# A change to a kernel

A Trainium2 kernel in raw Bass. Each change is traced through the code before it is run; then its result is given, and at the end why.

## The inputs

From the reference program:

~~~python
kernel_name = 'mk_adj_ffn_d1_adj_r2_4d13cf'
~~~

The reference program's inputs, by name, type and shape:

~~~text
x: float32 [16, 512, 128]
adj: float32 [512, 512]
L0_gnn_alpha_train: float32 [512]
L0_gnn_w: float32 [128, 128]
L0_gnn_d: float32 [128]
L0_gnn_fc_in_w: float32 [128, 128]
L0_gnn_fc_in_b: float32 [128]
L0_ffn_router_w: float32 [8, 128]
L0_ffn_w1: float32 [8, 341, 128]
L0_ffn_w2: float32 [8, 128, 341]
L0_ffn_w3: float32 [8, 341, 128]
~~~

## The kernel

This version passes the check below. Parts that the changes do not touch are left out, as marked.

~~~python
from contextlib import ExitStack
from math import comb
import numpy as np
import concourse.bass as bass
from concourse import mybir
F32 = mybir.dt.float32
F16 = mybir.dt.float16
U32 = mybir.dt.uint32
I32 = mybir.dt.int32
ALU = mybir.AluOpType
ACT = mybir.ActivationFunctionType
AX = mybir.AxisListType.X
P = 128
D = 128
N = 512
NC = N // P
NB = 16
TOKENS = NB * N
# ... lines 19 to 21 left out
GB = 4
NG = NB // GB
GT = GB * NC
E = 8
HID = 341
HC = 3
SLOT = 256
CAP = TOKENS + SLOT
DUMMY = E * CAP
ROWS = DUMMY + SLOT
NTILES = (2 * TOKENS + E * (SLOT - 1)) // SLOT
NTAB = 80
UNROLL = 8
NY = 4
FIRST = 16
ROW = D + 1 + E
MOVED = 16 * 2 * GB
assert MOVED == 16 * E
# ... lines 40 to 44 left out
def p2(n):
    return float(2.0 ** n)
C_ID, C_IOM, C_EB, C_TOK, C_SCAN, C_BIN, C_TILE, C_ONE, C_END = np.cumsum(
    [0, P, E, E, GT, P, 9, NTAB, E]).tolist()
def shape_constants():
# ... lines 50 to 53 left out
    tt = np.arange(GT)
    c[:, C_TOK:C_TOK + GT] = ((tt % GB) * NC + tt // GB)[None] * P + np.arange(P)[:, None]
    c[:, C_SCAN:C_SCAN + P] = (np.arange(P) % GT != 0)[None]
# ... lines 57 to 63 left out
    pad = np.zeros((SLOT, ROW), np.uint32)
    pad[:, D] = TOKENS + np.arange(SLOT)
    return c, h, pad
def wait_apart(eng, sem, value, tiny):
    eng.wait_ge(sem, value)
    tiny()
class Steps:
    def __init__(self, eng, sem, index, per):
        self.eng, self.sem, self.base, self.per, self.n = eng, sem, index * per, per, 0
    def done(self, ins):
        self.n += 1
        return ins.then_inc(self.sem, 1)
    def wait(self):
        self.eng.wait_ge(self.sem, self.base + self.n)
    def wait_apart(self, tiny):
        wait_apart(self.eng, self.sem, self.base + self.n, tiny)
    def end(self):
        assert self.n == self.per, (self.n, self.per)
def gnn_moe_kernel(nc, x, adj, adj_t, alpha, w_t, d, fc_w, fc_b, router_t, w1_t, w3_t, w2_t, c32, c16, pad, out):
    with ExitStack() as ctx:
        def sb(name, shape, dt):
            return ctx.enter_context(nc.sbuf_tensor(name, shape, dt))
        def sem(name):
            return ctx.enter_context(nc.semaphore(name))
        slots = nc.dram_tensor("slots", (ROWS, ROW), U32, kind="Internal").ap()
        k32 = sb("k32", [P, C_END], F32)
        k16 = sb("k16", [P, 3 * P], F16)
        ident16, tri16, ones16 = k16[:, 0:P], k16[:, P:2 * P], k16[:, 2 * P:3 * P]
        ident32 = k32[:, C_ID:C_ID + P]
        X = sb("X", [P, (NB + 2) * NC, D], F32)
# ... lines 94 to 96 left out
        B = sb("B", [P, 3, 2, NC, N], F16)
        sigc = sb("sigc", [P, NC], F32)
        alfc = sb("alfc", [P, NC], F32)
        G16 = sb("G16", [P, 2, 3, 3, D], F16)
        W1 = sb("W1", [P, 2, E, HC * P], F16)
        W3 = sb("W3", [P, 2, E, HC * P], F16)
        W2 = sb("W2", [P, 2, E, HC, D], F16)
        wr32 = sb("wr32", [P, E], F32)
        wr16 = sb("wr16", [P, 2, E], F16)
# ... lines 106 to 112 stand in the diff
        Uf = sb("Uf", [P, 2, GB * D], F32)
        U = sb("U", [P, 2, NC, GB * D], F16)
        stats = sb("stats", [P, 2, NC, 6], F32)
        mv = sb("mv", [P, 2, NC, 2], F32)
        var = sb("var", [P, 2, NC], F32)
# ... lines 118 to 122 left out
        stats2 = sb("stats2", [P, NC, NC, 6], F32)
        mv2 = sb("mv2", [P, NC, NC, 2], F32)
        var2 = sb("var2", [P, NC, NC], F32)
        rstd2 = sb("rstd2", [P, NC, NC], F32)
        xn2 = sb("xn2", [P, 2, NC, D], F32)
# ... lines 128 to 135 stand in the diff
        u16 = sb("u16", [P, 2, NC, 9], F16)
        bt = sb("bt", [P, 9], F32)
        btT = sb("btT", [9, D], F32)
        bcol = sb("bcol", [P, 1], F32)
        dcol = sb("dcol", [P, 2], F32)
        mx = sb("mx", [P, GT], F32)
        dl = sb("dl", [P, GT, E], F32)
        ex = sb("ex", [P, GT, E], F32)
        ssum = sb("ssum", [P, GT], F32)
        key = sb("key", [P, GT, E], F32)
        first = sb("first", [P, GT], F32)
        oh = sb("oh", [P, 2, GT, E], F32)
        rest = sb("rest", [P, GT, E], F32)
        m2 = sb("m2", [P, GT], F32)
        den = sb("den", [P, GT], F32)
        rden = sb("rden", [P, GT], F32)
        M16 = sb("M16", [P, E, GT], F16)
        incl = sb("incl", [P, E, GT], F32)
        pos = sb("pos", [P, E, GT], F32)
# ... lines 155 to 160 stand in the diff
        cnt = sb("cnt", [P, 4, E], F32)
        cnti = sb("cnti", [P, 2, E], I32)
        padrow = sb("padrow", [P, E], I32)
        z1w = Z1[:].rearrange("p k b d -> p (k b d)")
        uw = U[:].rearrange("p h k n -> p (h k n)").bitcast(F32)
        Gf = z1w[:, 0:9 * D].rearrange("p (r i d) -> p r i d", r=3, i=3)
        sig = z1w[:, 9 * D:9 * D + N]
# ... lines 168 to 170 left out
        ut = xn2[0:9].rearrange("p a k d -> p (a k d)")[:, 0:N]
        ind = stage[:, 0:3 * NTAB * E].rearrange("p (a t e) -> p a t e", a=3, t=NTAB)
        tabf = stage[:, 3 * NTAB * E:3 * NTAB * E + 6 * NTAB].rearrange("p (a t) -> p a t", a=6)
        tabi = stage[:, 3 * NTAB * E + 6 * NTAB:3 * NTAB * E + (10 + NY) * NTAB].bitcast(I32).rearrange("p (a t) -> p a t", a=4 + NY)
        Bw = B[:].rearrange("p a b k n -> p (a b k n)")
        at = [0]
        def carve(words16, dt, pattern, **k):
            a = Bw[:, at[0]:at[0] + words16]
            at[0] += words16
            if dt != F16:
                a = a.bitcast(dt)
            return a.rearrange(pattern, **k)
        XS = carve(UNROLL * 2 * 2 * ROW, U32, "p (r a w) -> p r a w", r=UNROLL, a=2)
        XSh, XSf = XS.bitcast(F16), XS.bitcast(F32)
        XTf = carve(2 * 2 * SLOT, F16, "p (r h s) -> p r h s", r=2, h=2)
        sil = carve(2 * 2 * HC * SLOT, F32, "p (r c s) -> p r c s", r=2, c=HC)
        hf = xn2[:].rearrange("p a k d -> p (a k d)")[:, 0:HC * SLOT].rearrange("p (c s) -> p c s", c=HC)
        Hh = carve(2 * 2 * HC * SLOT, F16, "p (r h c s) -> p r h c s", r=2, h=2, c=HC)
        Y = xn[:].rearrange("p q (r a) d -> p (q r) a d", a=2)
        assert at[0] <= 3 * 2 * NC * N
        ps = ctx.enter_context(nc.psum_tensor("ps", [P, 8, 512], F32))
        psT = ps[:, 0, :].bitcast(F16).rearrange("p (h n) -> p h n", h=2)
        psR = ps[:, 7, :]
        S = {}
        def s(name):
# ... lines 196 to 203 stand in the diff
            def step(t, u):
                if not isinstance(t, int) or t + 2 < NTILES:
                    early(t + 2, (u + 2) % UNROLL)
                if not isinstance(t, int) or t + 1 < NTILES:
                    front(t + 1, (u + 1) % UNROLL)
# ... lines 209 to 215 left out
            with eng.Fori(UNROLL, whole * UNROLL, UNROLL) as t0:
# ... lines 217 to 222 left out
        def _(sp):
            sp.dma_start(k32[:], c32).then_inc(s("in_w"), 16)
            sp.dma_start(wt, w_t).then_inc(s("in_w"), 16)
            sp.dma_start(dcol[:, 0:1], d).then_inc(s("in_w"), 16)
            sp.dma_start(fcw, fc_w).then_inc(s("in_w"), 16)
            sp.dma_start(bcol[:], fc_b).then_inc(s("in_w"), 16)
            sp.dma_start(alf, alpha.to_broadcast([P, N])).then_inc(s("in_a"), 16)
            sp.dma_start(adjT, adj_t.rearrange("(k p) n -> p k n", p=P)).then_inc(s("in_a"), 16)
            sp.dma_start(X[:, 0:GT, :], x_rows[:, 0:GT, :]).then_inc(s("in_x"), 16)
            sp.dma_start(adjN, adj.rearrange("(k p) n -> p k n", p=P)).then_inc(s("in_n"), 16)
            with nc.allow_non_contiguous_dma(reason="512 numbers"):
                sp.dma_start(alfc[:], alpha.rearrange("a (k p) -> p (a k)", p=P)).then_inc(s("in_n"), 16)
            sp.dma_start(k16[:], c16).then_inc(s("pad_st"), 16)
            sp.dma_start(wr32[:], router_t).then_inc(s("in_c"), 16)
            for g in range(1, NG):
                sp.wait_ge(s("in_x"), 16 * g)
                sp.dma_start(X[:, g * GT:(g + 1) * GT, :], x_rows[:, g * GT:(g + 1) * GT, :]).then_inc(s("in_x"), 16)
            sp.wait_ge(s("a_split"), 2)
            sp.dma_start(stage[:, 0:E * HID], w1_t).then_inc(s("in_f"), 16)
            sp.wait_ge(s("f_split"), 1)
            sp.dma_start(stage[:, 0:E * HID], w3_t).then_inc(s("in_f"), 16)
            sp.wait_ge(s("f_split"), 2)
            for c in range(HC):
                n = min(P, HID - c * P)
                sp.dma_start(stage[0:n, c * E * D:(c + 1) * E * D], w2_t[c * P:c * P + n, :]).then_inc(s("in_f"), 16)
            with sp.Fori(0, NG) as g:
                sp.wait_ge(s("x2_steps"), NC * (g + 1))
                sp.dma_start(out_rows[:, bass.ds(g * GT, GT), :], X[:, bass.ds(g * GT, GT), :]).then_inc(s("out_st"), 16)
# ... lines 251 to 256 stand in the diff
                moved = sp.value_load(tabi[0:1, 3 + NY, col], min_val=(NG - 1) * MOVED, max_val=NG * MOVED)
                padded = sp.value_load(tabi[0:1, 2, col], min_val=16, max_val=16 + MOVED)
                if u_free is not None:
                    sp.wait_ge(s(f"added{u % NY}"), u_free)
                sp.wait_ge(s("pad_st"), padded)
                for q in range(NC):
                    sp.wait_ge(s(f"moved{q}"), moved)
                sp.dma_start(XS[:, u], slots[bass.ds(r, SLOT), :].rearrange("(p a) w -> p a w", a=2)).then_inc(s(f"xs{u}"), 16)
            for t in range(UNROLL):
                load_tile(slice(t, t + 1), t)
            with sp.Fori(1, NTILES // UNROLL) as i:
                for u in range(UNROLL):
                    load_tile(bass.ds(i * UNROLL + u, 1), u, FIRST + 32 * (UNROLL // NY * (i - 1) + u // NY + 1))
            for t in range(NTILES // UNROLL * UNROLL, NTILES):
                load_tile(slice(t, t + 1), t % UNROLL, FIRST + 32 * ((t - UNROLL) // NY + 1))
            for n in range(NY):
                sp.wait_ge(s(f"added{n}"), FIRST + 32 * ((NTILES + NY - 1 - n) // NY))
        @block.gpsimd
        def _(pool):
            tiny = lambda: nc.gpsimd.tensor_tensor(spare[:, 2:3], mhalf[:, 0:1], mhalf[:, 0:1], ALU.add).then_inc(s("tick"), 1)
            nc.gpsimd.memset(mhalf[:], -0.5).then_inc(s("mhalf"), 1)
            nc.gpsimd.memset(Uf[:, 0, :], 0.0).then_inc(s("zero_out"), 1)
            nc.gpsimd.memset(X[:, NB * NC:, :], 0.0).then_inc(s("zero_x"), 1)
            nc.gpsimd.memset(W1[:, :, :, HID:], 0.0)
            nc.gpsimd.memset(W3[:, :, :, HID:], 0.0)
            nc.gpsimd.memset(W2[:, :, :, HC - 1, :], 0.0).then_inc(s("zero_w"), 1)
            nc.gpsimd.memset(uall[:, :, 0:1], p2(SU)).then_inc(s("u0"), 1)
            pool.wait_ge(s("zero_out"), 1)
            for a in range(2):
                nc.gpsimd.dma_start(out[TOKENS + a * P:TOKENS + (a + 1) * P, :], Uf[:, 0, 0:D]).then_inc(s(f"added{a}"), 16)
                nc.gpsimd.dma_start(slots[DUMMY + a * P:DUMMY + (a + 1) * P, :], pad[a * P:(a + 1) * P, :]).then_inc(
                    s(f"added{2 + a}"), 16)
            pool.wait_ge(s("mhalf"), 1)
            def ln1_rstd(b, q):
                pool.wait_ge(s("var"), b + 1)
                nc.gpsimd.tensor_tensor(rstd[:, q], var[:, q], mhalf[:], ALU.pow).then_inc(s("pow1"), 1)
                pool.wait_ge(s("pow1"), b + 1)
                nc.gpsimd.tensor_tensor(shift[:, q], negm[:, q], rstd[:, q], ALU.mult).then_inc(s("rstd"), 1)
            def ln1_lo(b, q):
                pool.wait_ge(s("xn_hi"), b + 1)
# ... lines 297 to 308 stand in the diff
                pool.wait_ge(s("pow2"), NC * g + q + 1)
                nc.gpsimd.tensor_tensor(shift2[:, q], negm2[:, q], rstd2[:, q], ALU.mult).then_inc(s("rstd2"), 1)
            def bias_add(b):
                pool.wait_ge(s("xn_ready"), b + 1)
                nc.gpsimd.tensor_tensor(X[:, bass.ds(b * NC, NC), :], X[:, bass.ds(b * NC, NC), :], biasf[:],
                                        ALU.add).then_inc(s("x_bias"), 1)
# ... lines 315 to 318 left out
            def body(g, tail, moves):
                if moves:
                    route(g - 2)
                for j in range(GB):
                    b = g * GB + j
# ... lines 324 to 360 stand in the diff
                before = [pool.value_load(tabi[0:1, 3 + n, col], min_val=FIRST, max_val=32 * NTAB) for n in range(NY)]
                for n in range(NY):
                    pool.wait_ge(s(f"added{n}"), before[n])
                pool.wait_ge(s("tick"), NG + t)
                wait_apart(pool, s("y_ready"), t + 1, tiny)
                for a in range(2):
                    nc.gpsimd.indirect_dma_start(
                        out=out, out_offset=bass.IndirectOffsetOnAxis(ap=XS[:, u, a, D:D + 1], axis=0),
                        in_=Y[:, u % NY, a, :], in_offset=None, compute_op=ALU.add).then_inc(s(f"added{u % NY}"), 16)
            with pool.Fori(0, NTILES // UNROLL) as i:
                for u in range(UNROLL):
                    add_tile(i * UNROLL + u, u, bass.ds(i * UNROLL + u, 1))
# ... lines 373 to 375 left out
        def _(act):
            copy = lambda o, i, sc=1.0: nc.scalar.activation(o, i, ACT.Copy, scale=sc)
# ... lines 378 to 381 left out
            def ln1_norm(b, q):
                act.wait_ge(s("rstd"), b + 1)
                for c in range(NC):
                    row = X[:, b * NC + c, :] if isinstance(b, int) else X[:, bass.ds(b * NC + c, 1), :].rearrange("p a d -> p (a d)")
                    ins = nc.scalar.activation(xn[:, q, c], row, ACT.Identity, scale=rstd[:, q, c:c + 1], bias=shift[:, q, c:c + 1])
                ins.then_inc(s("xn_ready"), 1)
            def ln1_hi(b, q):
                act.wait_ge(s("xn_ready"), b + 1)
                copy(Xh[:, q, 0], xn[:, q]).then_inc(s("xn_hi"), 1)
# ... lines 391 to 393 left out
            copy(B[:, 0, 0], adjT).then_inc(s("a_hi"), 1)
            act.wait_ge(s("a_full"), 2)
            copy(An[:, 0], adjN).then_inc(s("a_hi"), 1)
            for j in (1, 2):
                for i in range(NC):
                    act.wait_ge(s("pow_done"), (j - 1) * NC + i + 1)
                    copy(B[:, j, 0, i], ps[:, 4 + i, :], p2(SA[j + 1] - SA[1] - SA[j])).then_inc(s("pow_hi"), 1)
            def xt_evac(b, q):
                act.wait_ge(s("xt_done"), b + 1)
                copy(XT[:, q], psT).then_inc(s("xt_ready"), 1)
            def v_hi(b, q, r):
                act.wait_ge(s("v_done"), 2 * b + r + 1)
                copy(V[:, q, 0, r], ps[:, 1 + r, :], p2(SV[r + 1] - SA[r + 1])).then_inc(s("v_hi"), 1)
            def z_hi(b, j, cs):
                for c in cs:
                    act.wait_ge(s("z_done"), NC * b + c + 1)
                    z = ps[:, 3 + c % 2, 0:3 * D]
                    copy(Z2[:, 0, c, j, :], z[:, 0:D], p2(-SZ))
                    copy(Z1[:, c, j, :], z[:, D:2 * D], p2(-SZ)).then_inc(s("z_hi"), 1)
            def u_hi(g):
                for i in range(NC):
                    act.wait_ge(s("u_full"), NC * g + i + 1)
                    copy(U[:, 0, i], Uf[:, i % 2]).then_inc(s("u_hi"), 1)
            def ln2_norm(g, q):
                rows = X[:, bass.ds(g * GT, GT), :].rearrange("p (b k) d -> p b k d", k=NC)[:, :, q, :]
# ... lines 419 to 421 left out
                for c in range(GB):
                    ins = nc.scalar.activation(xn2[:, q % 2, c], rows[:, c, :], ACT.Identity, scale=rstd2[:, q, c:c + 1],
                                               bias=shift2[:, q, c:c + 1])
                ins.then_inc(s("xn2_ready"), 1)
            def ln2_hi(g, q, moved):
# ... lines 427 to 433 stand in the diff
            def expo(g):
                act.wait_ge(s("dl_ready"), g + 1)
                nc.scalar.activation(ex[:], dl[:], ACT.Exp, scale=p2(-SW)).then_inc(s("ex_ready"), 1)
            def weights(k):
                if k < 2:
                    act.wait_ge(s("in_f"), 16 * (k + 1))
                    src = stage[:, 0:E * HID].rearrange("p (e h) -> p e h", e=E)
                    copy((W1, W3)[k][:, 0, :, 0:HID], src, p2(SW)).then_inc(s("f_hi"), 1)
                else:
                    act.wait_ge(s("in_f"), 16 * (2 + HC))
                    act.wait_ge(s("zero_w"), 1)
                    for c in range(HC):
                        n = min(P, HID - c * P)
                        src = stage[0:n, c * E * D:(c + 1) * E * D].rearrange("p (e d) -> p e d", e=E)
                        ins = copy(W2[0:n, 0, :, c, :], src, p2(SW))
                    ins.then_inc(s("f_hi"), 1)
            def body(g, tail, moved):
                for j in range(GB):
                    b = g * GB + j
# ... lines 453 to 459 left out
                    if tail and j == 2:
                        ln2_hi(g - 1, 2, moved)
# ... lines 462 to 474 left out
                    if tail and j == 1:
                        ln2_norm(g - 1, 0)
                        ln2_hi(g - 1, 0, moved)
                        ln2_norm(g - 1, 1)
                        ln2_hi(g - 1, 1, moved)
                    if tail and j == 2:
                        rt_evac(g - 1, 0)
                        rt_evac(g - 1, 1)
                        ln2_hi(g - 1, 3, moved)
                    if not tail and j < 3:
                        weights(j)
                z_hi(g * GB + 3, 3, range(NC))
            body(0, False, False)
            body(1, True, False)
            with act.Fori(2, NG) as g:
                body(g, True, True)
# ... lines 491 to 497 stand in the diff
            def xt(t, u):
                q = u % 2
                act.reg_load(expert[u], tabi[0:1, 1, t:t + 1] if isinstance(t, int) else tabi[0:1, 1, bass.ds(t, 1)])
                act.wait_ge(s("fx_done"), t + 1)
                copy(XTf[:, q], ps[:, 6, 0:SLOT].bitcast(F16).rearrange("p (h s) -> p h s", h=2)).then_inc(s("fx_ready"), 1)
            def silu(t, q):
                for c in range(HC):
                    act.wait_ge(s(f"h_done{c}"), t + 1)
                    nc.scalar.activation(sil[:, q, c], ps[:, HC * q + c, 0:SLOT], ACT.Silu,
                                         scale=p2(-SW)).then_inc(s(f"sil{c}"), 1)
            expert = [act.alloc_register(f"act_expert{u}") for u in range(UNROLL)]
            def y_out(t, u):
                e = act.snap(expert[u], min_val=0, max_val=E - 1)
                act.wait_ge(s("y_done"), t + 1)
                if not (isinstance(t, int) and t < NY):
                    act.wait_ge(s(f"added{u % NY}"), y_free(t, u))
                for a in range(2):
# ... lines 515 to 525 stand in the diff
            v = nc.vector
            tiny = lambda: v.tensor_copy(spare[:, 0:1], spare[:, 1:2])
            v.memset(spare[:, 0:2], 0.0).then_inc(s("spare"), 1)
            dve.wait_ge(s("spare"), 1)
            def ln_stats(rows, q, name, index, st, m, ne, va, out_sem):
# ... lines 531 to 533 left out
                for c in range(NC):
                    ins = v.bn_stats(st_[:, c, :], rows(c))
# ... lines 536 to 541 left out
                v.tensor_scalar(ne[:, q], m_[:, :, 0], -1.0, None, ALU.mult)
                v.tensor_scalar(va_, m_[:, :, 1], EPS, None, ALU.add).then_inc(s(out_sem), 1)
                steps.end()
            def ln1_stats(b, q):
                ln_stats(lambda c: X[:, b * NC + c, :] if isinstance(b, int) else X[:, bass.ds(b * NC + c, 1), :].rearrange("p a d -> p (a d)"),
# ... lines 547 to 550 left out
            v.tensor_scalar(idt, ident32, 1.0 - DT, None, ALU.mult)
            w.done(v.tensor_copy(Wp[:, 0], ident32))
            w.wait()
            v.tensor_scalar(wd, wt, dcol[:, 1:2], None, ALU.mult).then_inc(s("wd"), 1)
            dve.wait_ge(s("wp_done"), 1)
            v.scalar_tensor_tensor(Wp[:, 1], ps[:, 7, 0:D], DT, idt, ALU.mult, ALU.add).then_inc(s("wp"), 1)
# ... lines 557 to 572 left out
            v.scalar_tensor_tensor(adjT, adjT, DT * 0.5 * p2(SA[1]), sig.unsqueeze(1).to_broadcast([P, NC, N]),
                                   ALU.mult, ALU.mult).then_inc(s("a_full"), 1)
# ... lines 575 to 580 left out
            for k in range(NC):
                ins = v.tensor_scalar(adjN[:, k, :], adjN[:, k, :], sigc[:, k:k + 1], DT * 0.5 * p2(SA[1]), ALU.mult, ALU.mult)
# ... lines 583 to 588 left out
            w.done(v.tensor_scalar(wr16[:, 0], wr32[:], p2(SW), None, ALU.mult))
            w.wait()
            v.scalar_tensor_tensor(wr16[:, 1], wr32[:], p2(SW), wr16[:, 0], ALU.mult, ALU.subtract).then_inc(s("router"), 1)
            dve.wait_ge(s("fw_done"), 3)
            for p in range(9):
                i, r = divmod(8 - p, 3)
                ins = v.tensor_scalar(Gf[:, r, 2 - i], ps[:, 1 + p // 3, (p % 3) * D:(p % 3 + 1) * D],
                                      comb(STEPS, p) * p2(SZ - SV[r]), None, ALU.mult)
            ins.then_inc(s("g_psum"), 1)
            dve.wait_ge(s("g_psum"), 1)
            for p in range(STEPS):
                for j in range(STEPS - p):
                    i, r = divmod(j, 3)
                    ins = v.scalar_tensor_tensor(Gf[:, r, 2 - i], Wp[:, p], DT * comb(p + j, j) * p2(SZ - SV[r]),
                                                 Gf[:, r, 2 - i], ALU.mult, ALU.add)
# ... lines 604 to 608 left out
            for j in (1, 2):
                for i in range(NC):
                    dve.wait_ge(s("pow_hi"), (j - 1) * NC + i + 1)
                    v.scalar_tensor_tensor(B[:, j, 1, i], ps[:, 4 + i, :], p2(SA[j + 1] - SA[1] - SA[j]), B[:, j, 0, i],
                                           ALU.mult, ALU.subtract).then_inc(s("pow_split"), 1)
# ... lines 614 to 619 left out
            for r in range(2):
                ins = v.tensor_scalar(uall[:, :, r + 1:r + 2], ps[:, 0, 0:8].rearrange("p (i r) -> p i r", r=2)[:, :, r:r + 1],
                                      p2(SU - SA[r + 1]), None, ALU.mult)
# ... lines 623 to 625 left out
            for n in (1, 2):
                dve.wait_ge(s("us_done"), 1 + n)
                w.done(v.tensor_scalar(uall[:, :, 3 * n:3 * n + 3], ps[:, 0, 12 * n:12 * n + 12].rearrange("p (i r) -> p i r", r=3),
                                       p2(-SA[3]), None, ALU.mult))
# ... lines 630 to 633 left out
            v.tensor_tensor(bt[:], ps[:, 0, 64:73], k32[:, C_BIN:C_BIN + 9], ALU.mult).then_inc(s("ub"), 1)
            dve.wait_ge(s("ut_done"), 1)
            w.done(v.tensor_copy(ut, ps[0:9, 4, :]))
            v.tensor_copy(btT[:], ps[0:9, 5, 0:D]).then_inc(s("ub"), 1)
            dve.wait_ge(s("bias_done"), 1)
            v.tensor_copy(biasf[:], ps[:, 6, :].rearrange("p (k d) -> p k d", k=NC)).then_inc(s("bias"), 1)
            v.tensor_copy(run[:], k32[:, C_EB:C_EB + E]).then_inc(s("route"), 1)
            w.done(v.tensor_copy(tok[:], k32[:, C_TOK:C_TOK + GT]))
            w.wait()
            dve.wait_ge(s("zero_x"), 1)
            dve.wait_ge(s("zero_out"), 1)
            for a in range(2):
                dve.wait_ge(s(f"added{a}"), FIRST)
            def v_lo(b, q, r):
                dve.wait_ge(s("v_hi"), 2 * b + r + 1)
                v.scalar_tensor_tensor(V[:, q, 1, r], ps[:, 1 + r, :], p2(SV[r + 1] - SA[r + 1]), V[:, q, 0, r],
                                       ALU.mult, ALU.subtract).then_inc(s("v_split"), 1)
            def z_lo(b, j, cs):
                for c in cs:
                    if c == 0:
                        dve.wait_ge(s("x_bias"), b + 1)
                    dve.wait_ge(s("z_hi"), NC * b + c + 1)
                    z = ps[:, 3 + c % 2, 0:3 * D]
                    if isinstance(b, int):
                        row = X[:, b * NC + c, :]
                    else:
                        row = X[:, bass.ds(b * NC + c, 1), :].rearrange("p a d -> p (a d)")
                    v.scalar_tensor_tensor(row, z[:, 2 * D:3 * D], p2(-SZ), row, ALU.mult, ALU.add)
                    v.scalar_tensor_tensor(Z2[:, 1, c, j, :], z[:, 0:D], p2(-SZ), Z2[:, 0, c, j, :],
                                           ALU.mult, ALU.subtract).then_inc(s("z_split"), 1)
            def u_all(g):
# ... lines 665 to 667 left out
                for i in range(NC):
# ... lines 669 to 671 left out
                    v.scalar_tensor_tensor(Uf[:, i % 2], ps[:, 5 + i % 2, :], p2(-SA[3]), Z1[:, i].rearrange("p b d -> p (b d)"),
                                           ALU.mult, ALU.add).then_inc(s("u_full"), 1)
# ... lines 674 to 676 left out
            def x2_chunk(g, q):
                st = Steps(dve, s("x2_steps"), g * NC + q, 1)
                dve.wait_ge(s("s2_done"), 2 * NC * g + NC + q + 1)
                rows = X[:, bass.ds(g * GT, GT), :].rearrange("p (b k) d -> p b k d", k=NC)[:, :, q, :]
                st.done(v.scalar_tensor_tensor(rows, ps[:, 5 + q % 2, :].rearrange("p (b d) -> p b d", b=GB), p2(-SA[3]), rows,
                                               ALU.mult, ALU.add))
                st.wait()
                row = lambda c: rows[:, c, :]
# ... lines 685 to 691 stand in the diff
            wide = lambda a: a.unsqueeze(2).to_broadcast([P, GT, E])
            def first_choice(g):
                st = Steps(dve, s("first"), g, 4)
                dve.wait_ge(s("logits"), g + 1)
                st.done(v.tensor_reduce(mx[:], lg, AX, ALU.max))
                st.wait()
                v.tensor_tensor(dl[:], lg, wide(mx[:]), ALU.subtract).then_inc(s("dl_ready"), 1)
                dve.wait_ge(s("dl_ready"), g + 1)
                st.done(v.scalar_tensor_tensor(key[:], dl[:], 0.0, iom, ALU.is_equal, ALU.mult))
# ... lines 701 to 703 left out
                st.done(v.tensor_tensor(oh[:, 0], key[:], wide(first[:]), ALU.is_equal))
                st.end()
            def second_choice(g):
# ... lines 707 to 709 left out
                st.done(v.scalar_tensor_tensor(rest[:], oh[:, 0], -2.0, ex[:], ALU.mult, ALU.add))
                st.wait()
                st.done(v.tensor_reduce(m2[:], rest[:], AX, ALU.max))
                v.tensor_reduce(ssum[:], ex[:], AX, ALU.add)
                st.wait()
                st.done(v.tensor_tensor(key[:], rest[:], wide(m2[:]), ALU.is_equal))
                st.wait()
                st.done(v.tensor_tensor(key[:], key[:], iom, ALU.mult))
# ... lines 718 to 720 left out
                st.done(v.tensor_tensor(oh[:, 1], key[:], wide(first[:]), ALU.is_equal))
                st.wait()
                v.tensor_tensor(M16[:].rearrange("p e t -> p t e"), oh[:, 0], oh[:, 1], ALU.add).then_inc(s("mask"), 1)
                st.end()
            def gates(g):
                st = Steps(dve, s("gates"), g, 5)
                dve.wait_ge(s("mask"), g + 1)
                st.done(v.scalar_tensor_tensor(den[:], ssum[:], 1e-9, m2[:], ALU.mult, ALU.add))
# ... lines 729 to 740 stand in the diff
                dve.wait_ge(s("prefix"), g + 1)
                total = psR[:, 2 * P:3 * P]
                before = psR[:, P:2 * P].rearrange("p (e t) -> p e t", e=E)
                st.done(v.tensor_tensor_scan(incl[:].rearrange("p e t -> p (e t)"), k32[:, C_SCAN:C_SCAN + P], total, 0.0,
                                             ALU.mult, ALU.add))
# ... lines 746 to 748 left out
                st.done(v.tensor_tensor(pos[:], pos[:], before, ALU.add))
                st.wait()
                st.done(v.tensor_tensor(pos[:], pos[:], run[:].unsqueeze(2).to_broadcast([P, E, GT]), ALU.add))
                st.wait()
                v.tensor_tensor(run[:], run[:], incl[:, :, GT - 1], ALU.add)
                for k in range(2):
                    ins = v.tensor_tensor(prod[:, k], oh[:, k], pos[:].rearrange("p e t -> p t e"), ALU.mult)
                st.done(ins)
                st.wait()
                st.done(v.tensor_reduce(slotf[:].rearrange("p k t -> p (k t)"), prod[:].rearrange("p k t e -> p (k t) e"),
# ... lines 759 to 765 stand in the diff
                if k < 2:
                    src = stage[:, 0:E * HID].rearrange("p (e h) -> p e h", e=E)
                    t = (W1, W3)[k]
                    ins = v.scalar_tensor_tensor(t[:, 1, :, 0:HID], src, p2(SW), t[:, 0, :, 0:HID], ALU.mult, ALU.subtract)
                else:
                    dve.wait_ge(s("zero_w"), 1)
                    for c in range(HC):
                        n = min(P, HID - c * P)
                        src = stage[0:n, c * E * D:(c + 1) * E * D].rearrange("p (e d) -> p e d", e=E)
                        ins = v.scalar_tensor_tensor(W2[0:n, 1, :, c, :], src, p2(SW), W2[0:n, 0, :, c, :],
                                                     ALU.mult, ALU.subtract)
                ins.then_inc(s("f_split"), 1)
            def body(g, tail):
                for j in range(GB):
                    b = g * GB + j
# ... lines 781 to 784 left out
                    if j == 2:
                        dve.wait_ge(s("in_x"), 16 * (min(g + 2, NG) if isinstance(g, int) else NG))
# ... lines 787 to 809 left out
                z_lo(g * GB + 3, 3, (0,))
                if tail:
                    gates(g - 1)
                z_lo(g * GB + 3, 3, (1, 2, 3))
# ... lines 814 to 828 left out
            st.done(v.tensor_copy(run3[:], run[:]))
            st.wait()
            first_choice(NG - 1)
            second_choice(NG - 1)
            gates(NG - 1)
            place(NG - 1)
            st = Steps(dve, s("tab_steps"), 0, 19)
# ... lines 836 to 842 stand in the diff
            st.done(v.tensor_scalar(cnti[:, 1], cnti[:, 0], SLOT.bit_length() - 1, None, ALU.logical_shift_right))
            st.wait()
            st.done(v.tensor_copy(cnt[:, 1], cnti[:, 1]))
            st.wait()
            st.done(v.tensor_tensor_scan(cnt[:, 2], k32[:, C_ONE:C_ONE + E], cnt[:, 1], 0.0, ALU.mult, ALU.add))
            st.done(v.tensor_scalar(cnt[:, 3], cnt[:, 1], -float(SLOT), float(CAP), ALU.mult, ALU.add))
# ... lines 849 to 853 left out
            v.tensor_tensor(ind[:, 1], ind[:, 0], over(cnt[:, 3]), ALU.mult)
            st.done(v.tensor_tensor(ind[:, 2], ind[:, 0], over(cnt[:, 1]), ALU.mult))
            st.wait()
            st.done(v.tensor_reduce(tabf[:, 0:3].rearrange("p a t -> p (a t)"), ind[:].rearrange("p a t e -> p (a t) e"),
                                    AX, ALU.add))
            st.wait()
            v.tensor_scalar(tabf[:, 5], tile_no, cnt[:, 2, E - 1:E], 0.0, ALU.subtract, ALU.max).then_inc(s("unneeded"), 1)
            dve.wait_ge(s("unneeded"), 1)
            st.done(v.tensor_tensor(tabf[:, 2], tabf[:, 2], tabf[:, 5], ALU.add))
            st.wait()
            st.done(v.scalar_tensor_tensor(tabf[:, 3], tile_no, float(SLOT), tabf[:, 1], ALU.mult, ALU.add))
            st.wait()
            v.tensor_scalar(tabi[:, 1], tabf[:, 0], float(E - 1), None, ALU.min)
            v.tensor_scalar(tabi[:, 0], tabf[:, 3], float(DUMMY), None, ALU.min)
            for n in range(NY):
                ins = v.tensor_scalar(tabi[:, 3 + n], tabf[:, 2], float(NY - 1 - n), None, ALU.add)
            st.done(ins)
            st.wait()
            waits = tabi[:, 3:3 + NY]
            st.done(v.tensor_scalar(waits, waits, NY.bit_length() - 1, 5, ALU.logical_shift_right, ALU.logical_shift_left))
            st.done(v.tensor_scalar(tabf[:, 3], tabf[:, 3], float(SLOT), None, ALU.add))
            st.wait()
            st.done(v.tensor_scalar(waits, waits, FIRST, None, ALU.add))
            st.done(v.tensor_tensor(ind[:, 0], tabf[:, 3].unsqueeze(2).to_broadcast([P, NTAB, E]), over(run3[:]), ALU.is_le))
            st.wait()
            st.done(v.tensor_reduce(tabf[:, 5], ind[:, 0], AX, ALU.add))
            st.wait()
            st.done(v.tensor_tensor(tabf[:, 5], tabf[:, 5], tabf[:, 0], ALU.add))
            st.wait()
            st.done(v.tensor_scalar(tabf[:, 5], tabf[:, 5], float(E - 1), 0.0, ALU.subtract, ALU.max))
            st.wait()
            v.tensor_scalar(tabi[:, 3 + NY], tabf[:, 5], -float(MOVED), float(NG * MOVED), ALU.mult, ALU.add)
            v.tensor_scalar(tabi[:, 2], tabf[:, 5], -float(MOVED), float(MOVED + 16), ALU.mult, ALU.add).then_inc(s("table"), 1)
            st.end()
            def hidden(t, q):
                def whole(c):
                    dve.wait_ge(s(f"sil{c}"), t + 1)
                    v.scalar_tensor_tensor(hf[:, c], ps[:, HC * q + c, SLOT:2 * SLOT], p2(-SW), sil[:, q, c],
                                           ALU.mult, ALU.mult).then_inc(s(f"h_whole{c}"), 1)
# ... lines 893 to 909 left out
        def _(pe):
            mm = nc.tensor.matmul
            def passes(out_ap, lhs, rhs, first, last):
                mm(out_ap, lhs(0), rhs(0), start=first, stop=False)
                mm(out_ap, lhs(0), rhs(1), start=False, stop=False)
                return mm(out_ap, lhs(1), rhs(0), start=False, stop=last)
# ... lines 916 to 940 left out
            pe.wait_ge(s("pad_st"), 16)
# ... lines 942 to 966 left out
            def xt(b, q):
                pe.wait_ge(s("xn_split"), b + 1)
                if not (isinstance(b, int) and b < 1):
                    pe.wait_ge(s("xt_ready"), b)
                for h in range(2):
                    for c in range(NC):
                        ins = nc.tensor.transpose(psT[:, h, c * P:(c + 1) * P], Xh[:, q, h, c, :], ident16)
                ins.then_inc(s("xt_done"), 1)
            def vv(b, q):
                if not (isinstance(b, int) and b < 1):
# ... lines 977 to 981 left out
            def zz(b, q, cs=range(NC)):
                pe.wait_ge(s("xt_ready"), b + 1)
                pe.wait_ge(s("v_split"), 2 * b + 2)
                for c in cs:
                    if not (isinstance(b, int) and b < 1 and c < 2):
                        pe.wait_ge(s("z_split"), NC * b + c - 1)
                    n = slice(c * P, (c + 1) * P)
                    for r in range(3):
                        ins = passes(ps[:, 3 + c % 2, 0:3 * D], lambda h: XT[:, q, h, n] if r == 0 else V[:, q, h, r - 1, n],
                                     lambda h: G16[:, h, r].rearrange("p i d -> p (i d)"), r == 0, r == 2)
                    ins.then_inc(s("z_done"), 1)
            def s2(g, second):
# ... lines 994 to 996 left out
                else:
                    src = lambda h, k: Z2[:, h, k].rearrange("p b d -> p (b d)")
                    pe.wait_ge(s("z_split"), NC * GB * (g + 1))
# ... lines 1000 to 1011 left out
            def rt(g, q):
                pe.wait_ge(s("xn2_lo"), NC * g + q + 1)
                if q < 2:
                    pe.wait_ge(s("x2_steps"), NC * g + q + 3)
                else:
                    pe.wait_ge(s("rt_ready"), NC * g + q - 1)
                bank = ps[:, 5 + q % 2, :].bitcast(F16)
# ... lines 1019 to 1025 stand in the diff
                if q == 0:
                    pe.wait_ge(s("route"), g + 1)
                for t in range(GB):
                    tt = q * GB + t
                    ins = passes(psR[:, tt * E:(tt + 1) * E], lambda h: XR[:, q % 2, h, t], lambda h: wr16[:, h], True, True)
# ... lines 1031 to 1037 left out
            def body(g, tail):
                for j in range(GB):
                    b = g * GB + j
# ... lines 1041 to 1059 left out
                zz(g * GB + 3, 1, (0, 1, 2))
                if tail:
                    prefix(g - 1)
                zz(g * GB + 3, 1, (3,))
# ... lines 1064 to 1078 left out
            def early(t, u):
                q = u % 2
                if isinstance(t, int):
                    pe.reg_load(expert[u], tabi[0:1, 1, t:t + 1])
                    pe.wait_ge(s(f"xs{u}"), 16 * (t // UNROLL + 1))
                else:
                    pe.reg_load(expert[u], tabi[0:1, 1, bass.ds(t, 1)])
                    pe.wait_ge(s(f"xs{u}"), 16 // UNROLL * (t - u) + 16)
                if not (isinstance(t, int) and t < 1):
                    pe.wait_ge(s("fx_ready"), t)
                bank = ps[:, 6, 0:SLOT].bitcast(F16)
                for h in range(2):
                    for a in range(2):
                        n = (h * 2 + a) * P
                        ins = nc.tensor.transpose(bank[:, n:n + P], XSh[:, u, a, h * D:(h + 1) * D], ident16)
                ins.then_inc(s("fx_done"), 1)
            def front(t, u):
                q = u % 2
                e = pe.snap(expert[u], min_val=0, max_val=E - 1)
                pe.wait_ge(s("fx_ready"), t + 1)
                for c in range(HC):
                    if not (isinstance(t, int) and t < 2):
                        pe.wait_ge(s(f"h_whole{c}"), t - 1)
                    for n, W in enumerate((W1, W3)):
                        wp = lambda h: W[:, h, bass.ds(e, 1), c * P:(c + 1) * P].rearrange("p a h -> p (a h)")
                        o = ps[:, HC * q + c, n * SLOT:(n + 1) * SLOT]
# ... lines 1105 to 1109 left out
            def back(t, u):
                q = u % 2
                e = pe.snap(expert[u], min_val=0, max_val=E - 1)
                pe.wait_ge(s("h_parts"), t + 1)
                if not (isinstance(t, int) and t < 1):
                    pe.wait_ge(s("y_ready"), t)
                for a in range(2):
                    o = ps[:, 7, a * D:(a + 1) * D]
                    for c in range(HC):
                        wp = lambda h: W2[:, h, bass.ds(e, 1), c, :].rearrange("p a d -> p (a d)")
# ... lines 1120 to 1122 left out
def kernel(x, adj, L0_gnn_alpha_train, L0_gnn_w, L0_gnn_d, L0_gnn_fc_in_w, L0_gnn_fc_in_b, L0_ffn_router_w,
# ... lines 1124 to 1127 left out
    c32, c16, pad = shape_constants()
    w1, w2, w3 = np.asarray(L0_ffn_w1), np.asarray(L0_ffn_w2), np.asarray(L0_ffn_w3)
    arrays = {
# ... lines 1131 to 1133 left out
        "in_alpha": f(np.asarray(L0_gnn_alpha_train).reshape(1, N)),
# ... lines 1135 to 1144 left out
        "in_pad": pad,
# ... lines 1146 to 1148 left out
    out = nc.dram_tensor("out_rows", (TOKENS + SLOT, D), F32, kind="ExternalOutput").ap()
    gnn_moe_kernel(nc, *args, out)
    r = _run(nc, [arrays], core_ids=[0])
    return np.asarray(r.results[0]["out_rows"])[0:TOKENS].reshape(NB, N, D)
~~~

## The check

Each version is built for the chip and then run in the instruction-level simulator with its race detector on. The run must end, and the outputs must be finite and agree with the reference within bounds. A version can fail by a data race, a semaphore race, a deadlock, NaN or inf, wrong values, a read of memory that it has not written, or a refusal by the build. The simulator fills memory that was never written with NaN and refuses most reads of bytes that still belong to an earlier tile.

## Change 1, to the kernel above

~~~diff
--- before.py
+++ after.py
@@ -106,7 +106,8 @@
         xn = sb("xn", [P, 2, NC, D], F32)
         Xh = sb("Xh", [P, 2, 2, NC, D], F16)
         XT = sb("XT", [P, 2, 2, N], F16)
-        V = sb("V", [P, 2, 2, 2, N], F16)
+        Vw = sb("Vw", [P, GT * ROW], F32)
+        V = Vw[:, 0:4 * N].bitcast(F16).rearrange("p (q h r n) -> p q h r n", q=2, h=2, r=2)
         Z2 = sb("Z2", [P, 2, NC, GB, D], F16)
         An = Z2[:].rearrange("p a k b d -> p a k (b d)")
         Z1 = sb("Z1", [P, NC, GB, D], F32)
@@ -128,8 +129,7 @@
         spare = sb("spare", [P, 3], F32)
         mhalf = sb("mhalf", [P, NC], F32)
         pay = sb("pay", [P, GT, ROW], U32)
-        payh = pay[:].bitcast(F16)
-        payf = pay[:].bitcast(F32)
+        pay_last = Vw[:].bitcast(U32).rearrange("p (t w) -> p t w", t=GT)
         XR = sb("XR", [P, 2, 2, NC, P], F16)
         biasf = sb("biasf", [P, NC, D], F32)
         uall = sb("uall", [P, NC, 9], F32)
@@ -155,6 +155,7 @@
         prod = sb("prod", [P, 2, GT, E], F32)
         slotf = sb("slotf", [P, 2, GT], F32)
         idx = sb("idx", [P, 2, GT], U32)
+        idx_last = sb("idx_last", [P, 2, GT], U32)
         run = sb("run", [P, E], F32)
         run3 = sb("run3", [P, E], F32)
         tok = sb("tok", [P, GT], F32)
@@ -196,8 +197,17 @@
             if name not in S:
                 S[name] = sem(name)
             return S[name]
+        def payload(g):
+            last = isinstance(g, int) and g == NG - 1
+            return (pay_last, idx_last[:]) if last else (pay[:], idx[:])
         x_rows = x.rearrange("b (k p) d -> p (b k) d", p=P)
         out_rows = out[0:TOKENS, :].rearrange("(t p) d -> p t d", p=P)
+        def pad_stores(eng, experts):
+            eng.wait_ge(s("pad_st"), 16)
+            eng.wait_ge(s("regions"), 1)
+            for e in experts:
+                row = eng.value_load(padrow[0:1, e:e + 1], min_val=0, max_val=DUMMY - SLOT)
+                eng.dma_start(slots[bass.ds(row, SLOT), :], pad).then_inc(s("pad_st"), 16)
         def y_free(t, u):
             return FIRST + (32 * (t // NY) if isinstance(t, int) else 32 // NY * (t - u % NY))
         def tiles_loop(eng, early, front, back):
@@ -251,6 +261,7 @@
             sp.wait_ge(s("out_st"), 16 * NG)
             for n in (2, 3):
                 sp.wait_ge(s(f"added{n}"), FIRST)
+            pad_stores(sp, range(0, E // 2))
             sp.wait_ge(s("table"), 1)
             def load_tile(col, u, u_free=None):
                 r = sp.value_load(tabi[0:1, 0, col], min_val=0, max_val=DUMMY)
@@ -297,12 +308,13 @@
                 nc.gpsimd.tensor_tensor(Xh[:, q, 1], xn[:, q], Xh[:, q, 0], ALU.subtract).then_inc(s("xn_split"), 1)
             def route(g):
                 wait_apart(pool, s("route"), g + 2, tiny)
-            def scatters(tiles):
+            def scatters(g, tiles):
+                rows, places = payload(g)
                 for tt in tiles:
                     for k in range(2):
                         nc.gpsimd.indirect_dma_start(
-                            out=slots, out_offset=bass.IndirectOffsetOnAxis(ap=idx[:, k, tt:tt + 1], axis=0),
-                            in_=pay[:, tt, :], in_offset=None).then_inc(s(f"moved{tt // GB}"), 16)
+                            out=slots, out_offset=bass.IndirectOffsetOnAxis(ap=places[:, k, tt:tt + 1], axis=0),
+                            in_=rows[:, tt, :], in_offset=None).then_inc(s(f"moved{tt // GB}"), 16)
             def ln2_rstd(g, q):
                 pool.wait_ge(s("var2"), NC * g + q + 1)
                 nc.gpsimd.tensor_tensor(rstd2[:, q], var2[:, q], mhalf[:], ALU.pow).then_inc(s("pow2"), 1)
@@ -324,37 +336,32 @@
                     ln1_lo(b + 1, (j + 1) % 2)
                     ln1_rstd(b + 2, j % 2)
                     if moves and j == 0:
-                        scatters(range(0, 3))
+                        scatters(g - 2, range(0, 3))
                     if moves and j == 1:
-                        scatters(range(6, 8))
+                        scatters(g - 2, range(6, 8))
                     bias_add(b)
                     if moves and j == 0:
-                        scatters(range(3, 6))
+                        scatters(g - 2, range(3, 6))
                     if moves and j == 1:
-                        scatters(range(8, 10))
+                        scatters(g - 2, range(8, 10))
                     if tail and j == 1:
                         ln2_rstds(g - 1, moves)
             def ln2_rstds(g, moves):
                 for q in range(NC):
                     ln2_rstd(g, q)
                     if moves:
-                        scatters(((10,), (11,), (12, 13), (14, 15))[q])
+                        scatters(g - 1, ((10,), (11,), (12, 13), (14, 15))[q])
             body(0, False, False)
             body(1, True, False)
             with pool.Fori(2, NG) as g:
                 body(g, True, True)
             route(NG - 2)
-            scatters(range(0, 7))
-            ln2_rstd(NG - 1, 0)
-            scatters((7,))
-            ln2_rstd(NG - 1, 1)
-            scatters((8, 9))
-            ln2_rstd(NG - 1, 2)
-            scatters((10, 11))
-            ln2_rstd(NG - 1, 3)
-            scatters(range(12, GT))
+            scatters(NG - 2, range(0, 7))
+            for q in range(NC):
+                ln2_rstd(NG - 1, q)
+                scatters(NG - 2, (7 + q,) if q < 3 else range(10, GT))
             route(NG - 1)
-            scatters(range(GT))
+            scatters(NG - 1, range(GT))
             pool.wait_ge(s("table"), 1)
             pool.wait_ge(s("out_st"), 16 * NG)
             def add_tile(t, u, col):
@@ -427,7 +434,7 @@
                 act.wait_ge(s("xn2_ready"), NC * g + q + 1)
                 if moved:
                     act.wait_ge(s(f"moved{q}"), MOVED * g)
-                copy(payh[:, q * GB:(q + 1) * GB, 0:D], xn2[:, q % 2]).then_inc(s("xn2_hi"), 1)
+                copy(payload(g)[0].bitcast(F16)[:, q * GB:(q + 1) * GB, 0:D], xn2[:, q % 2]).then_inc(s("xn2_hi"), 1)
             def rt_evac(g, q):
                 act.wait_ge(s("rt_done"), NC * g + q + 1)
                 copy(XR[:, q % 2].rearrange("p h t n -> p (h t n)"), ps[:, 5 + q % 2, :].bitcast(F16)).then_inc(s("rt_ready"), 1)
@@ -491,7 +498,7 @@
             u_hi(NG - 1)
             for q in range(NC):
                 ln2_norm(NG - 1, q)
-                ln2_hi(NG - 1, q, True)
+                ln2_hi(NG - 1, q, False)
             for q in range(NC):
                 rt_evac(NG - 1, q)
             expo(NG - 1)
@@ -515,11 +522,8 @@
                     ins = nc.scalar.activation(Y[:, u % NY, a], ps[:, 7, a * D:(a + 1) * D], ACT.Identity,
                                                scale=XSf[:, u, a, bass.ds(e + (D + 1), 1)])
                 ins.then_inc(s("y_ready"), 1)
-            act.wait_ge(s("pad_st"), 16)
+            pad_stores(act, range(E // 2, E))
             act.wait_ge(s("table"), 1)
-            for e in range(E):
-                row = act.value_load(padrow[0:1, e:e + 1], min_val=0, max_val=DUMMY - SLOT)
-                act.dma_start(slots[bass.ds(row, SLOT), :], pad).then_inc(s("pad_st"), 16)
             tiles_loop(act, xt, lambda t, u: silu(t, u % 2), y_out)
         @block.vector
         def _(dve):
@@ -685,7 +689,8 @@
                 ln_stats(row, q, "ln2_st", g * NC + q, stats2, mv2, negm2, var2, "var2")
             def ln2_lo(g, q):
                 dve.wait_ge(s("xn2_hi"), NC * g + q + 1)
-                v.tensor_tensor(payh[:, q * GB:(q + 1) * GB, D:2 * D], xn2[:, q % 2], payh[:, q * GB:(q + 1) * GB, 0:D],
+                rows = payload(g)[0].bitcast(F16)[:, q * GB:(q + 1) * GB, :]
+                v.tensor_tensor(rows[:, :, D:2 * D], xn2[:, q % 2], rows[:, :, 0:D],
                                 ALU.subtract).then_inc(s("xn2_lo"), 1)
             lg = psR[:, 0:P].rearrange("p (t e) -> p t e", e=E)
             iom = k32[:, C_IOM:C_IOM + E].unsqueeze(1).to_broadcast([P, GT, E])
@@ -729,12 +734,12 @@
                 v.tensor_tensor(rest[:], M16[:].rearrange("p e t -> p t e"), ex[:], ALU.mult)
                 st.wait()
                 st.done(v.tensor_scalar(den[:], den[:], 1.0, p2(SW), ALU.add, ALU.mult))
-                v.tensor_copy(pay[:, :, D], tok[:])
+                v.tensor_copy(payload(g)[0][:, :, D], tok[:])
                 st.wait()
                 st.done(v.reciprocal(rden[:], den[:]))
                 st.done(v.tensor_scalar(tok[:], tok[:], float(GT * P), None, ALU.add))
                 st.wait()
-                st.done(v.tensor_tensor(payf[:, :, D + 1:], rest[:], wide(rden[:]), ALU.mult))
+                st.done(v.tensor_tensor(payload(g)[0].bitcast(F32)[:, :, D + 1:], rest[:], wide(rden[:]), ALU.mult))
                 st.end()
             def place(g):
                 st = Steps(dve, s("place"), g, 6)
@@ -759,7 +764,7 @@
                                         AX, ALU.add))
                 st.wait()
                 dve.wait_ge(s("gates"), 5 * (g + 1))
-                v.tensor_copy(idx[:], slotf[:]).then_inc(s("route"), 1)
+                v.tensor_copy(payload(g)[1], slotf[:]).then_inc(s("route"), 1)
                 st.end()
             def weights(k):
                 dve.wait_ge(s("f_hi"), k + 1)
@@ -836,7 +841,7 @@
             first_row = k32[:, C_EB:C_EB + E]
             dve.wait_ge(s("route"), NG + 1)
             st.done(v.tensor_tensor(cnt[:, 0], run[:], first_row, ALU.subtract))
-            v.tensor_copy(padrow[:], run[:])
+            v.tensor_copy(padrow[:], run[:]).then_inc(s("regions"), 1)
             st.wait()
             st.done(v.tensor_scalar(cnti[:, 0], cnt[:, 0], float(SLOT - 1), None, ALU.add))
             st.wait()
@@ -1019,7 +1024,7 @@
                 for h in range(2):
                     for t in range(GB):
                         ins = nc.tensor.transpose(bank[:, (h * GB + t) * P:(h * GB + t + 1) * P],
-                                                  payh[:, q * GB + t, h * D:(h + 1) * D], ident16)
+                                                  payload(g)[0].bitcast(F16)[:, q * GB + t, h * D:(h + 1) * D], ident16)
                 ins.then_inc(s("rt_done"), 1)
             def logits(g, q):
                 pe.wait_ge(s("rt_ready"), NC * g + q + 1)
~~~

### Trace

1. Hunks, mostly in diff order.
 - `V` becomes an F16 view of the first 4*N words of the new `Vw` [P, GT*ROW].
 - `payh` and `payf` go. `pay_last` is a U32 view of all of `Vw`.
 - `idx_last` is added.
 - `payload(g)` gives (`pay_last`, `idx_last`) for the Python integer 3, otherwise (`pay`, `idx`). `pad_stores` is a new helper on `pad_st` and `regions`.
 - SP issues pads 0..3 before its `table` wait.
 - `scatters` takes g. The tail split of group 2 on Pool changes, and group 3 scatters from `pay_last`.
 - `ln2_hi` writes `payload(g)`. The last call passes `moved=False`.
 - ACT issues pads 4..7 before `table`.
 - `ln2_lo`, `gates`, `place` and PE `rt` use `payload(g)`.
 - `padrow` copy now increments `regions`.

2. Sizes and views. ROW = 128+1+8 = 137, so `Vw` has 16*137 = 2192 words. `V` needs 2*2*2*512 = 4096 F16, which is 2048 words, so 0:4*N is exact. `pay_last` uses 16 rows of 137 words. Growth is 144 words of 4 bytes plus 32 words for `idx_last`, 704 bytes a partition. The total cannot be formed from the printed lines. The views use the same bitcast and slicing forms as `pay` did, and engines and operand types do not change.

3. Does `payload` choose the same buffer on every engine? In `Fori(2, NG)` g is a register expression, so g-1 and g-2 give `pay` and `idx`. `ln2_rstds(g, moves)` passes g-1 = register-minus-1 to `scatters` while the data belong to g-2. Both select `pay`, so the different label changes nothing. After the loop, `scatters(NG - 2, ...)` has 2, which gives `pay`. `scatters(NG - 1, ...)`, `gates(NG - 1)`, `place(NG - 1)` and ACT `ln2_hi(NG - 1, ...)` have 3, which gives the last buffers. Group 2 in the tail covers 0..6, 7, 8, 9, 10..15: sixteen tiles, each once.

4. Can ACT overwrite `V` while PE still reads it? PE reads `V` in `zz`, ending with `ins.then_inc(s("z_done"), 1)`. ACT's `z_hi(g * GB + 3, 3, range(NC))` waits for `NC * b + c + 1` up to 64 at b = 15, and only afterwards comes `u_hi(NG - 1)` and `ln2_hi(NG - 1, ...)`. DVE's `v_lo` writes are behind `v_split`, which PE awaited before `zz`. The alias of `V` is closed by the `z_done` wait.

5. Are all words of `pay_last` written before the scatter reads them? ACT writes words 0..63 as hi, DVE writes 64..127 as lo, `gates` writes word 128 from `tok` and 129..136 from `rest`. `place` waits `gates` 5*(g+1) = 20 before its `route` increment, and Pool's `route(NG - 1)` waits 5. The lo writes precede through `xn2_lo`, PE, and `logits`. Nothing is unwritten.

6. Pads. `padrow` is copied from `run` after `dve.wait_ge(s("route"), NG + 1)`, then increments `regions`; both loaders wait `regions` 1. SP takes 0..3, ACT 4..7: 8*16 = 128, and 16+128 = 144 = MOVED+16, the larger value in `tabi[:, 2]`. The smaller value 16 can come only from the `k16` load, since both pad issuers wait for 16 first. Pad rows start at the final `run`, beyond every scattered row of that expert, and fit in CAP. No cycle arises: `regions` depends on DVE, which needs neither SP's nor ACT's pads.

7. The removed wait: `act.wait_ge(s(f"moved{q}"), MOVED * g)` with g = 3, value 384, stood before the last `ln2_hi`. It protected `pay`, which now needs no protection for group 3. Did it also order anything else? `moved{q}` gets, per group, 4 tiles * 2 * 16 = 128 increments: groups 0, 1, 2 lift it to 384 and group 3 to 512. For groups 1 and 2, `ln2_hi` in the loop still waits 128 and 256, so group g+1's scatters are issued only after group g's have landed.

8. For group 3, is there another line that holds its scatters until `moved{q}` reaches 384? Pool issues `scatters(NG - 2, ...)` with no wait on completion, then `ln2_rstd(NG - 1, q)` waits `var2` and `pow2`, then `route(NG - 1)` waits `route` 5. That comes from DVE `place(3)`, which depends on logits, ACT's `xn2_hi` and `ex_ready`; none of the printed links now waits on `moved`. `tiny` is a Pool add and waits on no DMA. DVE lines 814 to 828 are left out, and nothing is claimed of them.

9. So group 2 and group 3 scatters can be in flight together on `moved{q}`. Who waits in between? SP: `sp.wait_ge(s(f"moved{q}"), moved)` with `tabi[:, 3 + NY]` = 512 - 128*`tabf[:, 5]`. For a tile wholly inside `run3`, `tabf[:, 5]` is 1 and the wait is 384. Example for q = 0: 256 from groups 0 and 1, then 120 from group 2 with 8 engine increments missing, and 8 early ones from group 3, also gives 384.

10. Does the one Pool queue order them? The Trainium skill's DMA page says the sixteen SDMA engines finish independently, and that with two DMAs in flight on one semaphore a wait can pass before the earlier one has landed, because the later one's increments fill the count. Issue order on Pool therefore does not close it. The kernel's own style agrees: `sp.wait_ge(s("in_x"), 16 * g)` stands before each next load on the same queue.

11. Consequence: the load of `slots` into `XS` may pass `moved` 384 with group 2 rows missing. Tile 0 of a well-filled expert is such a tile: about 2*8192/8 = 2048 rows per expert, three quarters before group 3, so several 256-row tiles qualify. The wait is met by different increments, before any consequence in data.

12. Weighing. The `V` alias, the pad split and the tables hold on the printed lines. The fault likely met first is the ambiguous count of 384 on `moved{q}`, left by `ln2_hi(NG - 1, q, False)`. The forecast is a semaphore race; a stale read of `slots` would follow from it and ranks behind. The remaining doubt is whether the detector counts one queue's DMAs as ordered, or an unseen line restores the order.

Verdict before the run: it fails with a semaphore race (chance of passing: 21 in 100).

### Result

The version failed with a semaphore race.

~~~text
SemaphoreRace: SP (I-195) waits for semaphore $115 moved0 >= 384, which can be met by Pool (I-1525) (incremented it to 272), Pool (I-1528) (incremented it to 288), Pool (I-1531) (incremented it to 304), Pool (I-1534) (incremented it to 320), Pool (I-1537) (incremented it to 336), Pool (I-1540) (incremented it to 352), Pool (I-1543) (incremented it to 368), Pool (I-1546) (incremented it to 384) and also by Pool (I-1639) (incremented it to 400), Pool (I-1642) (incremented it to 416), Pool (I-1645) (incremented it to 432), Pool (I-1648) (incremented it to 448), Pool (I-1651) (incremented it to 464), Pool (I-1654) (incremented it to 480), Pool (I-1657) (incremented it to 496), Pool (I-1660) (incremented it to 512): on hardware the wait may pass after either.
~~~

## Trying a fix

Steps 7 to 9 found this fault. SP (I-195) waits for `moved0` at 384; the listed Pool increments to 272 through 384 belong to group 2, those to 400 through 512 to group 3. Passing `False` to the last `ln2_hi` set it off; Pool needs its own wait, for all four `moved{q}`.

~~~diff
--- before.py
+++ after.py
@@ -361,4 +361,6 @@
                 ln2_rstd(NG - 1, q)
                 scatters(NG - 2, (7 + q,) if q < 3 else range(10, GT))
+            for q in range(NC):
+                pool.wait_ge(s(f"moved{q}"), MOVED * (NG - 1))
             route(NG - 1)
             scatters(NG - 1, range(GT))
~~~

Pool now issues group 3's scatters only after all four counts reach 384, so the increments to 400 and beyond follow every one that SP's wait counts. `pay_last` can still be filled while group 2 moves. Pool waits only for DMAs it has already issued, so no cycle arises, and `tick` keeps its count. The remaining risk is a second fault hidden by the first, in the `Vw` alias or the split pads; both held in the trace, so a pass is likely. Chance of passing: 86 in 100.

The patched version passed the check.

The pass confirms that with this wait the check reports nothing, in the `Vw` alias and the split pads as well; neither was tested alone, and the patched version was not run on a chip. The patch cures the fault but gives up the overlap of group 3's scatters with group 2's landing; `pay_last` still fills meanwhile. "Pool needs its own wait" is too strong: a separate semaphore for group 3 would also do.

## Why change 1 failed

The rule comes from the message and from the DMA page of the Trainium skill: DMAs in flight together on one semaphore can fill each other's count. Before the change, `ln2_hi(NG - 1, q, True)` made ACT wait `MOVED * g` before writing group 3's payload, which held back `xn2_hi`, the logits, `place`, `route` and so group 3's scatters.

A chip could be harmed (not run): SP could load `slots` before all of group 2's rows have landed, as the same page reports for shared semaphores.

The trace in hindsight. Steps 7 to 10 decided it.

Step 3 is false where it says `ln2_rstds` "passes g-1 = register-minus-1 to `scatters` while the data belong to g-2". The call is `ln2_rstds(g - 1, moves)` and inside it `scatters(g - 1, ...)`, so the value passed is the loop's g-2, which is the data's group. The buffer chosen is `pay` either way.

The first result settles the doubt whether the detector takes the issue order on one queue as enough here, and whether a left-out line restores the order: neither is so. The patched version passes with one ordering wait on each `moved{q}`.

To carry over. When double-buffering makes a wait look needless, check whether that wait also kept two batches of DMAs on one semaphore apart; if a later wait names the first batch's total, give the second batch its own semaphore or put an ordering wait before it.
